# A change to a kernel

A Trainium2 kernel in Tile for eight cores. Each change is traced through the code before it is run; then its result is given, and at the end why.

## The inputs

From the reference program:

~~~python
kernel_name = 'mk_metaformer_d1_conv_nchw256_r2_adef15'
~~~

The reference program's inputs, by name, type and shape, before any split over the cores:

~~~text
x: bfloat16 [16, 128, 32, 32]
L0_conv_W_qkv: bfloat16 [384, 128]
L0_conv_W_out: bfloat16 [128, 128]
L0_conv_b_out: bfloat16 [128]
L0_conv_g_norm: bfloat16 [128]
L0_conv_g_out: bfloat16 [128]
L0_ffn_gate_w: bfloat16 [128, 8]
L0_ffn_gate_b: bfloat16 [8]
L0_ffn_W1: bfloat16 [8, 128, 256]
L0_ffn_b1: bfloat16 [8, 256]
L0_ffn_W2: bfloat16 [8, 256, 128]
L0_ffn_b2: bfloat16 [8, 128]
~~~

## The kernel

This version passes the check below. Lines that stand in the diff are not repeated here, as marked.

~~~python
import numpy as np
from concourse import mybir, bass
from concourse.libnrt import PhysicalAddress, get_dma_mask_from_physical, logical_to_physical_core_id
F32 = mybir.dt.float32
F16 = mybir.dt.float16
BF = mybir.dt.bfloat16
AF = mybir.ActivationFunctionType
OP = mybir.AluOpType
AX = mybir.AxisListType
POOL = mybir.EngineType.Pool
SP = mybir.EngineType.SP
N = 1024
NT = 8
E = 8
SCALE = 32 ** -0.5
CORES = [list(range(8))]
def input_shard_spec():
    return {"x": (("core_a", "core_b", "hbm"), None, None, None)}
def _constants():
# ... lines 20 to 282 stand in the diff
                    mask = get_dma_mask_from_physical(arm.pa.phys, root)
# ... lines 284 to 299 stand in the diff
~~~

## The check

Each version is built for the chip and then run in the instruction-level simulator with its race detector on. The run must end, and the outputs must be finite and agree with the reference within bounds. A version can fail by a data race, a semaphore race, a deadlock, NaN or inf, wrong values, a read of memory that it has not written, or a refusal by the build. The simulator fills memory that was never written with NaN and refuses most reads of bytes that still belong to an earlier tile. Tile gives a tile its slot at its first write; tiles of one tag take their slots in the order in which the code first writes them, while other ready work may be reordered; a deadlock over slots is found when the kernel is built. The race detector takes semaphore waits and drains, with what follows from them, as order. Queue order serves between TensorE's matmuls and transposes, except in the row-tile case below; on another engine it does not order a compute instruction's write after an earlier compute instruction's read, whatever the distance. It also counts as data races, when nothing orders them, two engines on one PSUM bank and 32-partition quadrant, reads included; two matmuls from different row tiles of one tiling mode into one bank and quadrant; and two Pool instructions in which different Q7 cores both read or both write the same 16 partitions, the cores being counted from each operand's start partition. A wait on an engine's compute instruction covers its earlier compute instructions. Most reads of SBUF or PSUM bytes last written under another tensor's name are refused, padding included.

## Change 1, to the kernel above

~~~diff
--- before.py
+++ after.py
@@ -20,263 +20,309 @@
     eye = np.eye(128, dtype=np.float32)
     cen = eye - 1.0 / 128
     head = np.kron(np.eye(4, dtype=np.float32), np.ones((32, 32), np.float32))
-    sel = np.zeros((128, NT, 128), np.float32)
+    ones = np.ones((128, 8), np.float32)
+    first = np.concatenate([cen, eye, ones, head[:, ::32], -eye, head], 1)
+    sel = np.zeros((32, NT, 128), np.float32)
+    hsel = np.zeros((32, NT, 128), np.float32)
     for t in range(NT):
         sel[t, t, :] = 1.0
-    hsel = np.zeros((128, NT, 128), np.float32)
-    for t in range(NT):
         for h in range(4):
             hsel[4 * t + h, t, 32 * h:32 * h + 32] = -1.0
-    ones = np.ones((128, 8), np.float32)
-    return np.concatenate([eye, -eye, cen, head, ones, sel.reshape(128, -1), hsel.reshape(128, -1)], 1).astype(np.float16)
+    second = np.concatenate([sel.reshape(32, -1), hsel.reshape(32, -1)], 1)
+    return first.astype(np.float16), second.astype(np.float16)
 def kernel(tc, ins, outs):
     nc = tc.nc
     x_in, out = ins["x"], outs[0]
     nb = x_in.shape[0]
-    consts_np = _constants()
-    table = nc.inline_tensor(consts_np)
+    c1_np, c2_np = _constants()
+    table1 = nc.inline_tensor(c1_np)
+    table2 = nc.inline_tensor(c2_np)
     out_v = out.rearrange("(r b) c h w -> b c r (h w)", b=nb)
+    HALF = N // 2
+    halves = [slice(0, HALF), slice(HALF, N)]
+    chunks = [(0, 0, 1024), (1, 0, 768), (1, 768, 256)]
     with (
         tc.sbuf_pool(name="cst", bufs=1) as cst,
-        tc.sbuf_pool(name="work", bufs=2) as wk,
-        tc.sbuf_pool(name="hp", bufs=4) as hpool,
-        tc.psum_pool(name="psA", bufs=2) as psA,
-        tc.psum_pool(name="psC", bufs=1) as psC,
-        tc.psum_pool(name="psS", bufs=2) as psS,
+        tc.sbuf_pool(name="work", bufs=4) as wk,
+        tc.sbuf_pool(name="hp", bufs=8) as hpool,
         tc.tile_pool(name="dr", bufs=1, space=bass.MemoryType.DRAM) as dr,
     ):
-        recv = [cst.tile([128, 7, N], BF, name=f"recv{b}") for b in range(nb)]
-        with tc.collective(replica_groups=CORES, shared_outs=[r[:] for r in recv], sems=nb) as cc:
-            xs = []
-            for b in range(nb):
-                xt = cst.tile([128, N], BF, name=f"x{b}")
-                nc.sync.dma_start(out=xt[:], in_=x_in[b].rearrange("c h w -> c (h w)"))
-                xs.append(xt)
-            K = cst.tile([128, consts_np.shape[1]], F16, name="K")
-            nc.scalar.dma_start(out=K[:], in_=table[:])
+        recv = [cst.tile([128, 7, w], BF, name=f"recv{i}") for i, (_, _, w) in enumerate(chunks)]
+        with tc.collective(replica_groups=CORES, shared_outs=[r[:] for r in recv], sems=len(chunks)) as cc:
+            xs = [cst.tile([128, N], BF, name=f"x{b}") for b in range(nb)]
+            xv = [x_in[b].rearrange("c h w -> c (h w)") for b in range(nb)]
+            K = cst.tile([128, c1_np.shape[1]], F16, name="K")
+            K2 = cst.tile([32, c2_np.shape[1]], F16, name="K2")
+            wq = cst.tile([128, 3, 128], BF, name="wq")
+            wo = cst.tile([128, 128], BF, name="wo")
+            gnorm = cst.tile([128, 1], BF, name="gnorm")
+            bout = cst.tile([128, 1], BF, name="bout")
+            gow = cst.tile([8, 128], BF, name="gow")
+            gate = cst.tile([128, E], BF, name="gate")
+            gb = cst.tile([128, E], BF, name="gb")
+            vec = cst.tile([16, 128], BF, name="vec")
+            b2 = cst.tile([E, 128], BF, name="b2")
+            w1 = cst.tile([128, E, 256], BF, name="w1")
+            w2 = cst.tile([128, 2 * E, 128], BF, name="w2")
+            nc.sync.dma_start(out=xs[0][:, halves[0]], in_=xv[0][:, halves[0]])
+            nc.scalar.dma_start(out=K[:, 0:264], in_=table1[:, 0:264])
+            nc.sync.dma_start(out=xs[0][:, halves[1]], in_=xv[0][:, halves[1]])
+            nc.scalar.dma_start(out=wq[:], in_=ins["L0_conv_W_qkv"].rearrange("(j o) c -> o j c", j=3))
+            nc.gpsimd.dma_start(out=gnorm[:], in_=ins["L0_conv_g_norm"][:].unsqueeze(1))
+            nc.sync.dma_start(out=K2[:], in_=table2[:])
+            nc.scalar.dma_start(out=K[:, 264:], in_=table1[:, 264:])
             nc.scalar.preload_act_table_set("natural_log_exp_and_others")
-            eye, neg, cen, head = (K[:, i * 128:(i + 1) * 128] for i in range(4))
-            one1 = K[:, 512:513]
-            hsel = K[:, 1544:1544 + 1024].rearrange("p (t c) -> p t c", t=NT)
-            sel = K[:, 520:520 + 1024].rearrange("p (t c) -> p t c", t=NT)
-            wq = cst.tile([128, 3, 128], BF, name="wq")
-            nc.scalar.dma_start(out=wq[:], in_=ins["L0_conv_W_qkv"].rearrange("(j o) c -> o j c", j=3))
-            vec = cst.tile([19, 128], BF, name="vec")
-            nc.gpsimd.dma_start(out=vec[16:17, :], in_=ins["L0_conv_g_norm"][None, :])
-            nc.gpsimd.dma_start(out=vec[17:18, :], in_=ins["L0_conv_b_out"][None, :])
-            nc.gpsimd.dma_start(out=vec[18:19, :], in_=ins["L0_conv_g_out"][None, :])
-            nc.gpsimd.dma_start(out=vec[0:16, :], in_=ins["L0_ffn_b1"].rearrange("e (j p) -> (e j) p", j=2))
-            wo = cst.tile([128, 128], BF, name="wo")
-            nc.scalar.dma_start(out=wo[:], in_=ins["L0_conv_W_out"][:, :])
-            gow = cst.tile([128, 128], BF, name="gow")
-            nc.gpsimd.dma_start(out=gow[:], in_=ins["L0_conv_g_out"][:].partition_broadcast(128))
-            gate = cst.tile([128, E], BF, name="gate")
+            for h in halves:
+                nc.sync.dma_start(out=xs[1][:, h], in_=xv[1][:, h])
+            nc.sync.dma_start(out=wo[:], in_=ins["L0_conv_W_out"][:, :])
+            nc.gpsimd.dma_start(out=gow[:], in_=ins["L0_conv_g_out"][:].partition_broadcast(8))
+            nc.gpsimd.dma_start(out=bout[:], in_=ins["L0_conv_b_out"][:].unsqueeze(1))
             nc.gpsimd.dma_start(out=gate[:], in_=ins["L0_ffn_gate_w"][:, :])
-            gb = cst.tile([128, E], BF, name="gb")
             nc.gpsimd.dma_start(out=gb[:], in_=ins["L0_ffn_gate_b"][:].partition_broadcast(128))
-            b2 = cst.tile([E, 128], BF, name="b2")
+            nc.gpsimd.dma_start(out=vec[:], in_=ins["L0_ffn_b1"].rearrange("e (j p) -> (e j) p", j=2))
             nc.gpsimd.dma_start(out=b2[:], in_=ins["L0_ffn_b2"][:, :])
-            w1 = cst.tile([128, E, 256], BF, name="w1")
             nc.sync.dma_start(out=w1[:], in_=ins["L0_ffn_W1"].rearrange("e c h -> c e h"))
-            w2 = cst.tile([128, 2 * E, 128], BF, name="w2")
             nc.sync.dma_start(out=w2[:], in_=ins["L0_ffn_W2"].rearrange("e (j p) c -> p (e j) c", j=2))
-            vps = psS.tile([128, 19], F32, name="small")
-            nc.tensor.matmul(vps[:], vec[:], eye[0:19, 0:19], start=True, stop=True)
-            cols = cst.tile([128, 19], F32, name="cols")
-            nc.vector.tensor_copy(cols[:], vps[:])
-            gnorm, bout = cols[:, 16:17], cols[:, 17:18]
-            wps = psA.tile([128, 3, 128], F32, name="A")
-            for j in range(3):
-                nc.tensor.matmul(wps[:, j, :], wq[:, j, :], eye, start=True, stop=True)
-            wT = cst.tile([128, 3, 128], F16, name="wT")
-            nc.vector.tensor_scalar(wT[:], wps[:], gnorm, None, op0=OP.mult)
-            ops = psS.tile([128, 128], F32, name="small")
-            nc.tensor.matmul(ops[:], wo[:], eye, start=True, stop=True)
-            woT = cst.tile([128, 128], F16, name="woT")
-            nc.vector.tensor_copy(woT[:], ops[:])
-            selg = cst.tile([128, NT, 128], F16, name="selg")
-            nc.vector.scalar_tensor_tensor(
-                selg[:], sel, 128 ** 0.5, gow[:].unsqueeze(1).to_broadcast([128, NT, 128]), op0=OP.mult, op1=OP.mult)
-            rpad = cst.tile([128, 128], F16, name="rpad")
-            nc.vector.memset(rpad[:], 0.0)
-            qpad = cst.tile([128, 128], F16, name="qpad")
-            nc.vector.memset(qpad[:], 0.0)
-            biases = cst.tile([128, 3], F32, name="biases")
+            cen, eye, one1, hcol = K[:, 0:128], K[:, 128:256], K[:, 256:257], K[:, 264:268]
+            neg, head = K[:, 268:396], K[:, 396:524]
+            sel = K2[0:8, 0:1024].rearrange("p (t c) -> p t c", t=NT)
+            hsel = K2[:, 1024:2048].rearrange("p (t c) -> p t c", t=NT)
             lnscale = (1.0 / 128 * 1024, 1.0, 1.0 / 128)
             lnbias = (1e-12 / 128 * 1e-6 * 1024, 1e-12, 1e-5)
-            expbias = (0.5 * float(np.log(1024.0)), 0.0, 0.0)
-            ebias = cst.tile([128, 1], F32, name="ebias")
-            nc.vector.memset(ebias[:], expbias[0])
+            biases = cst.tile([128, 4], F32, name="biases")
             for i in range(3):
                 nc.vector.memset(biases[:, i:i + 1], lnbias[i])
-            def rows(dst, sq, kind, lhs):
-                sp = psS.tile([128, NT], F32, name="small")
-                for t in range(NT):
-                    nc.tensor.matmul(sp[:, t:t + 1], sq[:, t * 128:(t + 1) * 128], one1, start=True, stop=True)
-                ln = wk.tile([128, NT], F32, name="ln")
-                nc.scalar.activation(ln[:], sp[:], AF.Ln, scale=lnscale[kind], bias=biases[:, kind:kind + 1])
-                nc.scalar.activation(rpad[:, 0:NT], ln[:], AF.Exp, scale=-0.5, bias=ebias[:] if kind == 0 else 0.0)
-                tp = psS.tile([128, 128], F16, name="small")
-                nc.tensor.transpose(tp[:], rpad[:], eye)
-                rt = wk.tile([128, 128], F16, name="rt")
-                nc.vector.tensor_copy(rt[:], tp[:])
-                for t in range(NT):
-                    nc.tensor.matmul(dst[:, t * 128:(t + 1) * 128], lhs[:, t, :], rt[:], start=True, stop=True)
-            def centred(src):
-                xc = psA.tile([128, N], F32, name="A")
-                for h in range(2):
-                    nc.tensor.matmul(xc[:, h * 512:(h + 1) * 512], cen, src[:, h * 512:(h + 1) * 512], start=True, stop=True)
-                sq = wk.tile([128, N], F16, name="sq")
-                nc.scalar.activation(sq[:], xc[:], AF.Square)
-                return xc, sq
-            x2s, xns, cwbs, cw8s = [], [], [], []
-            def conv(b):
+            nc.vector.memset(biases[:, 3:4], 0.5 * float(np.log(1024.0)))
+            x2s = [cst.tile([128, N], F16, name=f"x2{b}") for b in range(nb)]
+            xns = [cst.tile([128, N], F16, name=f"xn{b}") for b in range(nb)]
+            cwbs = [cst.tile([128, E, N], F16, name=f"cwb{b}") for b in range(nb)]
+            cw8s = [cst.tile([E, N], F16, name=f"cw8{b}") for b in range(nb)]
+            cols = cst.tile([128, 16], F32, name="cols")
+            wT = cst.tile([128, 3, 128], F16, name="wT")
+            woT = cst.tile([128, 128], F16, name="woT")
+            selg = cst.tile([8, NT, 128], F16, name="selg")
+            def weights1(psA):
+                wps = psA.tile([128, 3, 128], F32, name="A")
+                for j in range(3):
+                    nc.tensor.matmul(wps[:, j, :], wq[:, j, :], eye, start=True, stop=True)
+                gf = cst.tile([128, 1], F32, name="gf")
+                nc.vector.tensor_copy(gf[:], gnorm[:])
+                nc.vector.tensor_scalar(wT[:], wps[:], gf[:], None, op0=OP.mult)
+            boutf = cst.tile([128, 1], F32, name="boutf")
+            def weights2(psA):
+                ops = psA.tile([128, 144], F32, name="A")
+                nc.tensor.matmul(ops[:, 0:128], wo[:], eye, start=True, stop=True)
+                nc.tensor.matmul(ops[:, 128:144], vec[:], eye[0:16, 0:16], start=True, stop=True)
+                nc.vector.tensor_copy(woT[:], ops[:, 0:128])
+                nc.vector.tensor_copy(cols[:], ops[:, 128:144])
+                nc.vector.scalar_tensor_tensor(
+                    selg[:], sel, 128 ** 0.5, gow[:].unsqueeze(1).to_broadcast([8, NT, 128]), op0=OP.mult, op1=OP.mult)
+                nc.vector.tensor_copy(boutf[:], bout[:])
+            def conv(b, psA, psS):
                 xt = xs[b]
+                def stats(sq, kind):
+                    sp = psS.tile([128, 136], F32, name="small")
+                    for t in range(NT):
+                        nc.tensor.matmul(sp[:, t:t + 1], sq[t // 4][:, (t % 4) * 128:(t % 4 + 1) * 128], one1, start=True, stop=True)
+                    ln = wk.tile([128, NT], F32, name="ln")
+                    nc.scalar.activation(ln[:], sp[:, 0:NT], AF.Ln, scale=lnscale[kind], bias=biases[:, kind:kind + 1])
+                    r = wk.tile([128, NT], F16, name="r")
+                    nc.scalar.activation(r[:], ln[:], AF.Exp, scale=-0.5, bias=biases[:, 3:4] if kind == 0 else 0.0)
+                    return transpose(sp, r, NT)
+                def transpose(sp, r, n):
+                    nc.tensor.matmul(sp[0:n, 8:136], r[:], eye, start=True, stop=True)
+                    rt = wk.tile([32, 128], F16, name="rt")
+                    nc.vector.tensor_copy(rt[0:n, :], sp[0:n, 8:136])
+                    return rt[0:n, :]
+                def spread(lhs, rt, h):
+                    dst = psA.tile([128, HALF], F32, name="A")
+                    for t in range(4):
+                        nc.tensor.matmul(dst[:, t * 128:(t + 1) * 128], lhs[:, 4 * h + t, :], rt, start=True, stop=True)
+                    return dst
+                def centred(src):
+                    xc, sq = [], []
+                    for h in halves:
+                        p = psA.tile([128, HALF], F32, name="A")
+                        nc.tensor.matmul(p[:], cen, src[:, h], start=True, stop=True)
+                        s = wk.tile([128, HALF], BF, name="sq")
+                        nc.scalar.activation(s[:], p[:], AF.Square)
+                        xc.append(p)
+                        sq.append(s)
+                    return xc, sq
                 xc, sq = centred(xt)
-                xcs = wk.tile([128, N], F16, name="xcs")
-                nc.vector.tensor_copy(xcs[:], xc[:])
-                rb = psA.tile([128, N], F32, name="A")
-                rows(rb, sq, 0, sel)
-                xr = wk.tile([128, N], F16, name="xr")
-                nc.vector.tensor_tensor(xr[:], xcs[:], rb[:], op=OP.mult)
-                qt = psA.tile([128, NT, 4, 32], F32, name="A")
-                for t in range(NT):
-                    nc.tensor.matmul(qt[:, t], xr[:, t * 128:(t + 1) * 128], wT[:, 0, :], start=True, stop=True)
-                nc.vector.tensor_reduce(qpad[:, 0:4 * NT], qt[:].rearrange("p t h d -> p (t h) d"), axis=AX.X, op=OP.max)
-                mp = psS.tile([128, 128], F16, name="small")
-                nc.tensor.transpose(mp[:], qpad[:], eye)
-                mt = wk.tile([128, 128], F16, name="rt")
-                nc.vector.tensor_copy(mt[:], mp[:])
-                qp = psA.tile([128, N], F32, name="A")
-                for t in range(NT):
-                    ts = slice(t * 128, (t + 1) * 128)
-                    nc.tensor.matmul(qp[:, ts], wT[:, 0, :], xr[:, ts], start=True, stop=False)
-                    nc.tensor.matmul(qp[:, ts], hsel[:, t, :], mt[:], start=False, stop=True)
-                eq = wk.tile([128, N], F16, name="eq")
-                nc.scalar.activation(eq[:], qp[:], AF.Exp)
-                kp = psA.tile([128, N], F32, name="A")
-                for h in range(2):
-                    nc.tensor.matmul(kp[:, h * 512:(h + 1) * 512], wT[:, 1, :], xr[:, h * 512:(h + 1) * 512], start=True, stop=True)
+                yield
+                rt = stats(sq, 0)
+                yield
+                xr = []
+                for h in range(2):
+                    rb = spread(sel, rt, h)
+                    t = wk.tile([128, HALF], F16, name="xr")
+                    nc.vector.tensor_tensor(t[:], xc[h][:], rb[:], op=OP.mult)
+                    xr.append(t)
+                yield
+                tile = lambda t: xr[t // 4][:, (t % 4) * 128:(t % 4 + 1) * 128]
+                qm = wk.tile([128, 4 * NT], F16, name="qm")
+                for h in range(2):
+                    qt = psA.tile([128, 4, 4, 32], F32, name="A")
+                    for t in range(4):
+                        nc.tensor.matmul(qt[:, t], tile(4 * h + t), wT[:, 0, :], start=True, stop=True)
+                    nc.vector.tensor_reduce(qm[:, 16 * h:16 * h + 16], qt[:].rearrange("p t h d -> p (t h) d"), axis=AX.X, op=OP.max)
+                sp = psS.tile([128, 136], F32, name="small")
+                mt = transpose(sp, qm, 32)
+                yield
+                mk2 = wk.tile([128, 2], F16, name="mk2")
+                for h in range(2):
+                    kp = psA.tile([128, HALF], F32, name="A")
+                    nc.tensor.matmul(kp[:], wT[:, 1, :], xr[h][:], start=True, stop=True)
+                    nc.vector.tensor_reduce(mk2[:, h:h + 1], kp[:], axis=AX.X, op=OP.max)
                 mk = wk.tile([128, 1], F16, name="mk")
-                nc.vector.tensor_reduce(mk[:], kp[:], axis=AX.X, op=OP.max)
-                kt = psA.tile([128, NT, 128], F32, name="A")
-                for t in range(NT):
-                    nc.tensor.matmul(kt[:, t, :], xr[:, t * 128:(t + 1) * 128], wT[:, 1, :], start=True, stop=False)
-                    nc.tensor.matmul(kt[:, t, :], mk[:].to_broadcast([128, 128]), neg, start=False, stop=True)
-                ek = wk.tile([128, NT, 128], F16, name="ek")
-                nc.scalar.activation(ek[:], kt[:], AF.Exp)
-                vp = psA.tile([128, NT, 128], F32, name="A")
-                for t in range(NT):
-                    nc.tensor.matmul(vp[:, t, :], xr[:, t * 128:(t + 1) * 128], wT[:, 2, :], start=True, stop=True)
-                vt = wk.tile([128, NT, 128], F16, name="vt")
-                nc.scalar.copy(vt[:], vp[:])
-                sp = psA.tile([128, N], F32, name="A")
-                for h in range(2):
-                    nc.tensor.matmul(sp[:, h * 512:(h + 1) * 512], head, eq[:, h * 512:(h + 1) * 512], start=True, stop=True)
-                rq = wk.tile([128, N], F16, name="rq")
+                nc.vector.tensor_tensor(mk[:], mk2[:, 0:1], mk2[:, 1:2], op=OP.max)
+                yield
+                eq = []
+                for h in range(2):
+                    qp = psA.tile([128, HALF], F32, name="A")
+                    for t in range(4):
+                        ts = slice(t * 128, (t + 1) * 128)
+                        nc.tensor.matmul(qp[:, ts], wT[:, 0, :], xr[h][:, ts], start=True, stop=False)
+                        nc.tensor.matmul(qp[:, ts], hsel[:, 4 * h + t, :], mt, start=False, stop=True)
+                    e = wk.tile([128, HALF], F16, name="eq")
+                    nc.scalar.activation(e[:], qp[:], AF.Exp)
+                    eq.append(e)
+                yield
+                sp = psS.tile([128, 168], F32, name="small")
+                for t in range(NT):
+                    nc.tensor.matmul(sp[:, 136 + 4 * t:140 + 4 * t], eq[t // 4][:, (t % 4) * 128:(t % 4 + 1) * 128], hcol, start=True, stop=True)
+                rs = wk.tile([128, 4 * NT], F16, name="rs")
                 with nc.allow_low_precision(reason="fp16 operand of a matmul"):
-                    nc.vector.reciprocal(rq[:], sp[:])
-                qn = wk.tile([128, N], F16, name="qn")
-                nc.vector.tensor_tensor(qn[:], eq[:], rq[:], op=OP.mult)
-                cp = psS.tile([128, 256], F32, name="small")
-                for t in range(NT):
-                    nc.tensor.matmul(cp[:, 0:128], vt[:, t, :], ek[:, t, :], start=(t == 0), stop=(t == NT - 1))
-                kp1 = psS.tile([128, 1], F32, name="small")
-                for t in range(NT):
-                    nc.tensor.matmul(kp1[:], ek[:, t, :], one1, start=(t == 0), stop=(t == NT - 1))
+                    nc.vector.reciprocal(rs[:], sp[:, 136:168])
+                st = transpose(sp, rs, 32)
+                yield
+                ek, vt = [], []
+                for h in range(2):
+                    kt = psA.tile([128, 4, 128], F32, name="A")
+                    for t in range(4):
+                        nc.tensor.matmul(kt[:, t, :], tile(4 * h + t), wT[:, 1, :], start=True, stop=False)
+                        nc.tensor.matmul(kt[:, t, :], mk[:].to_broadcast([128, 128]), neg, start=False, stop=True)
+                    e = wk.tile([128, 4, 128], F16, name="ek")
+                    nc.scalar.activation(e[:], kt[:], AF.Exp)
+                    ek.append(e)
+                yield
+                for h in range(2):
+                    vp = psA.tile([128, 4, 128], F32, name="A")
+                    for t in range(4):
+                        nc.tensor.matmul(vp[:, t, :], tile(4 * h + t), wT[:, 2, :], start=True, stop=True)
+                    v = wk.tile([128, 4, 128], F16, name="vt")
+                    nc.scalar.copy(v[:], vp[:])
+                    vt.append(v)
+                yield
+                qn = []
+                for h in range(2):
+                    rq = spread(hsel, st, h)
+                    t = wk.tile([128, HALF], F16, name="qn")
+                    nc.vector.tensor_tensor(t[:], eq[h][:], rq[:], op=OP.mult)
+                    qn.append(t)
+                yield
+                cp = psS.tile([128, 129], F32, name="small")
+                for t in range(NT):
+                    nc.tensor.matmul(cp[:, 0:128], vt[t // 4][:, t % 4, :], ek[t // 4][:, t % 4, :], start=(t == 0), stop=(t == NT - 1))
+                for t in range(NT):
+                    nc.tensor.matmul(cp[:, 128:129], ek[t // 4][:, t % 4, :], one1, start=(t == 0), stop=(t == NT - 1))
                 ctx = wk.tile([128, 128], F16, name="ctx")
-                nc.vector.scalar_tensor_tensor(ctx[:], cp[:, 0:128], SCALE, head, op0=OP.mult, op1=OP.mult)
+                nc.vector.scalar_tensor_tensor(ctx[:], cp[:, 0:128], -SCALE, head, op0=OP.mult, op1=OP.mult)
                 rk = wk.tile([128, 1], F32, name="rk")
-                nc.vector.reciprocal(rk[:], kp1[:])
+                nc.vector.reciprocal(rk[:], cp[:, 128:129])
+                yield
                 gp = psS.tile([128, 128], F32, name="small")
                 nc.tensor.matmul(gp[:], ctx[:], woT[:], start=True, stop=True)
                 g = wk.tile([128, 128], F16, name="g")
                 nc.vector.tensor_scalar(g[:], gp[:], rk[:], None, op0=OP.mult)
-                yp = psC.tile([128, N], F32, name="acc")
-                for h in range(2):
-                    nc.tensor.matmul(yp[:, h * 512:(h + 1) * 512], g[:], qn[:, h * 512:(h + 1) * 512], start=True, stop=True)
-                sq2 = wk.tile([128, N], F16, name="sq")
-                nc.scalar.activation(sq2[:], yp[:], AF.Square, bias=bout)
-                yb = wk.tile([128, N], F32, name="yb")
-                nc.vector.tensor_scalar(yb[:], yp[:], bout, None, op0=OP.add)
-                ib = psA.tile([128, N], F32, name="A")
-                rows(ib, sq2, 1, selg)
-                z = wk.tile([128, N], F16, name="z")
-                nc.vector.tensor_tensor(z[:], yb[:], ib[:], op=OP.mult)
-                x2 = cst.tile([128, N], F16, name=f"x2{b}")
-                nc.vector.tensor_tensor(x2[:], z[:], xt[:], op=OP.add)
-                x2s.append(x2)
-                xc2, sq3 = centred(x2)
-                xcs2 = wk.tile([128, N], F16, name="xcs")
-                nc.vector.tensor_copy(xcs2[:], xc2[:])
-                rb2 = psA.tile([128, N], F32, name="A")
-                rows(rb2, sq3, 2, sel)
-                xn = cst.tile([128, N], F16, name=f"xn{b}")
-                nc.vector.tensor_tensor(xn[:], xcs2[:], rb2[:], op=OP.mult)
-                xns.append(xn)
+                yield
+                yp, sq = [], []
+                for h in range(2):
+                    y = psA.tile([128, HALF], F32, name="A")
+                    nc.tensor.matmul(y[:], g[:], qn[h][:], start=True, stop=True)
+                    s = wk.tile([128, HALF], BF, name="sq")
+                    nc.scalar.activation(s[:], y[:], AF.Square, bias=boutf[:])
+                    yp.append(y)
+                    sq.append(s)
+                yield
+                rt = stats(sq, 1)
+                yield
+                x2 = x2s[b]
+                for h in range(2):
+                    ib = spread(selg, rt, h)
+                    z = wk.tile([128, HALF], F16, name="z")
+                    nc.vector.scalar_tensor_tensor(z[:], yp[h][:], boutf[:], ib[:], op0=OP.add, op1=OP.mult)
+                    nc.vector.tensor_tensor(x2[:, halves[h]], z[:], xt[:, halves[h]], op=OP.add)
+                yield
+                xc, sq = centred(x2)
+                yield
+                rt = stats(sq, 2)
+                yield
+                xn = xns[b]
+                for h in range(2):
+                    rb = spread(sel, rt, h)
+                    nc.vector.tensor_tensor(xn[:, halves[h]], xc[h][:], rb[:], op=OP.mult)
+                yield
                 lp = psS.tile([128, NT, E], F32, name="small")
                 for t in range(NT):
                     nc.tensor.matmul(lp[:, t, :], xn[:, t * 128:(t + 1) * 128], gate[:], start=True, stop=True)
                 sh = [128, NT, E]
                 lg = wk.tile(sh, F32, name="lg")
                 nc.vector.tensor_tensor(lg[:], lp[:], gb[:].unsqueeze(1).to_broadcast(sh), op=OP.add)
-                m1 = wk.tile([128, NT], F32, name="m1")
-                nc.vector.tensor_reduce(m1[:], lg[:], axis=AX.X, op=OP.max)
+                m8 = wk.tile(sh, F32, name="m8")
+                for t in range(NT):
+                    nc.vector.max(m8[:, t, :], lg[:, t, :])
                 d = wk.tile(sh, F32, name="d")
-                nc.vector.tensor_tensor(d[:], lg[:], m1[:].unsqueeze(2).to_broadcast(sh), op=OP.subtract)
+                nc.vector.tensor_tensor(d[:], lg[:], m8[:, :, 0:1].to_broadcast(sh), op=OP.subtract)
+                yield
                 p = wk.tile(sh, F32, name="p")
                 nc.scalar.activation(p[:], d[:], AF.Exp)
-                d1 = wk.tile(sh, F32, name="d1")
-                nc.vector.tensor_scalar(d1[:], d[:], 0.0, -1e30, op0=OP.is_ge, op1=OP.mult)
-                nc.vector.tensor_tensor(d1[:], d1[:], d[:], op=OP.add)
-                m2 = wk.tile([128, NT], F32, name="m2")
-                nc.vector.tensor_reduce(m2[:], d1[:], axis=AX.X, op=OP.max)
                 top = wk.tile(sh, F32, name="top")
-                nc.vector.tensor_tensor(top[:], d[:], m2[:].unsqueeze(2).to_broadcast(sh), op=OP.is_ge)
+                nc.vector.tensor_tensor(top[:], lg[:], m8[:, :, 1:2].to_broadcast(sh), op=OP.is_ge)
                 s = wk.tile([128, NT], F32, name="s")
                 nc.vector.tensor_reduce(s[:], p[:], axis=AX.X, op=OP.add)
-                rs = wk.tile([128, NT], F32, name="rs")
+                nc.vector.tensor_tensor(top[:], top[:], p[:], op=OP.mult)
+                rs = wk.tile([128, NT], F32, name="rs2")
                 nc.vector.reciprocal(rs[:], s[:])
-                nc.vector.tensor_tensor(top[:], top[:], p[:], op=OP.mult)
-                cw = wk.tile([128, E, NT], F16, name="cw")
-                nc.vector.tensor_tensor(cw[:].rearrange("p e t -> p t e"), top[:], rs[:].unsqueeze(2).to_broadcast(sh), op=OP.mult)
-                ct = psS.tile([64, 128], F16, name="small")
-                nc.tensor.transpose(ct[:], cw[:].rearrange("p e t -> p (e t)"), eye)
-                cs = wk.tile([64, 128], F16, name="cs")
-                nc.vector.tensor_copy(cs[:], ct[:])
+                cw = wk.tile([128, NT, E], F16, name="cw")
+                nc.vector.tensor_tensor(cw[:], top[:], rs[:].unsqueeze(2).to_broadcast(sh), op=OP.mult)
+                yield
                 cd = dr.tile([E, N], F16, name=f"cd{b}")
-                nc.sync.dma_start(out=cd[:].rearrange("e (t p) -> (e t) p", t=NT), in_=cs[:])
-                cwb = cst.tile([128, E, N], F16, name=f"cwb{b}")
+                for h in range(2):
+                    cp = psA.tile([E, HALF], F32, name="A")
+                    for t in range(4):
+                        nc.tensor.matmul(cp[:, t * 128:(t + 1) * 128], cw[:, 4 * h + t, :], eye, start=True, stop=True)
+                    nc.vector.tensor_copy(cw8s[b][:, halves[h]], cp[:])
+                nc.sync.dma_start(out=cd[:], in_=cw8s[b][:])
                 for q in range(4):
                     nc.sync.dma_start(
-                        out=cwb[:, 2 * q:2 * q + 2, :].rearrange("p e n -> p (e n)"),
+                        out=cwbs[b][:, 2 * q:2 * q + 2, :].rearrange("p e n -> p (e n)"),
                         in_=cd[2 * q:2 * q + 2, :].rearrange("e n -> (e n)").partition_broadcast(128))
-                cw8 = cst.tile([E, N], F16, name=f"cw8{b}")
-                nc.sync.dma_start(out=cw8[:], in_=cd[:])
-                cwbs.append(cwb)
-                cw8s.append(cw8)
-            def moe(b):
+            def moe(psH, psC, chunk):
+                b, lo, w = chunk
                 xn, cwb = xns[b], cwbs[b]
-                acc = psC.tile([128, N], F32, name="acc")
+                acc = psC.tile([128, w], F32, name="acc")
+                parts = [slice(o, min(o + 512, w)) for o in range(0, w, 512)]
+                shift = lambda s: slice(lo + s.start, lo + s.stop)
                 for e in range(E):
                     for j in range(2):
-                        hp = psA.tile([128, N], F32, name="A")
-                        for h in range(2):
-                            nc.tensor.matmul(hp[:, h * 512:(h + 1) * 512], w1[:, e, j * 128:(j + 1) * 128],
-                                             xn[:, h * 512:(h + 1) * 512], start=True, stop=True)
-                        hs = hpool.tile([128, N], F16, name="hs")
+                        hp = psH.tile([128, w], F32, name="H")
+                        for s in parts:
+                            nc.tensor.matmul(hp[:, s], w1[:, e, j * 128:(j + 1) * 128], xn[:, shift(s)], start=True, stop=True)
+                        hs = hpool.tile([128, w], F16, name="hs")
                         nc.scalar.activation(hs[:], hp[:], AF.Gelu, bias=cols[:, 2 * e + j:2 * e + j + 1])
-                        hw = hpool.tile([128, N], F16, name="hw")
-                        nc.vector.tensor_tensor(hw[:], hs[:], cwb[:, e, :], op=OP.mult)
-                        for h in range(2):
-                            nc.tensor.matmul(acc[:, h * 512:(h + 1) * 512], w2[:, 2 * e + j, :],
-                                             hw[:, h * 512:(h + 1) * 512], start=(e + j == 0), stop=False)
-                for h in range(2):
-                    nc.tensor.matmul(acc[:, h * 512:(h + 1) * 512], b2[:], cw8s[b][:, h * 512:(h + 1) * 512], start=False, stop=True)
-                o = cst.tile([128, N], BF, name=f"o{b}")
-                nc.vector.tensor_tensor(o[:], acc[:], x2s[b][:], op=OP.add)
+                        hw = hpool.tile([128, w], F16, name="hw")
+                        nc.vector.tensor_tensor(hw[:], hs[:], cwb[:, e, lo:lo + w], op=OP.mult)
+                        for s in parts:
+                            nc.tensor.matmul(acc[:, s], w2[:, 2 * e + j, :], hw[:, s], start=(e + j == 0), stop=False)
+                for s in parts:
+                    nc.tensor.matmul(acc[:, s], b2[:], cw8s[b][:, shift(s)], start=False, stop=True)
+                o = cst.tile([128, w], BF, name=f"o{b}_{lo}")
+                nc.vector.tensor_tensor(o[:], acc[:], x2s[b][:, lo:lo + w], op=OP.add)
                 return o
-            def deliver(b, o):
+            def deliver(i, o):
+                b, lo, w = chunks[i]
                 for arm in tc.SwitchCoreId([POOL], n=512):
                     rank = arm.logical % 8
                     root = logical_to_physical_core_id(arm.logical - rank, arm.node_id_4, trn_type="TRN2")
@@ -284,16 +330,36 @@
                     if rank == 0:
                         base = arm.logical
                         n_in = sum(get_dma_mask_from_physical(logical_to_physical_core_id(base + r, arm.node_id_4, trn_type="TRN2"), root).bit_count() for r in range(1, 8))
-                        cc.wait_entry_barrier(synchronizes=[recv[b][:]])
-                        cc.wait_inc(cc.sems[b], n_in, acquire=[recv[b][:]])
+                        cc.wait_entry_barrier(synchronizes=[recv[i][:]])
+                        cc.wait_inc(cc.sems[i], n_in, acquire=[recv[i][:]])
                         continue
                     to = PhysicalAddress.from_phys(root)
-                    cc.remote_dma(recv[b][:, rank - 1, :], o[:], remote_sem=cc.sems[b], pid=to.pnc,
+                    cc.remote_dma(recv[i][:, rank - 1, :], o[:], remote_sem=cc.sems[i], pid=to.pnc,
                                   routing_id=arm.pa.rid, dma_engine_mask=mask)
                 with tc.If(nc.sync.partition_id() == 0):
-                    nc.sync.dma_start(out=out_v[b, :, 0:1, :], in_=o[:].unsqueeze(1))
-                    nc.sync.dma_start(out=out_v[b, :, 1:8, :], in_=recv[b][:])
-            for b in range(nb):
-                conv(b)
-            for b in range(nb):
-                deliver(b, moe(b))
+                    nc.sync.dma_start(out=out_v[b, :, 0:1, lo:lo + w], in_=o[:].unsqueeze(1))
+                    nc.sync.dma_start(out=out_v[b, :, 1:8, lo:lo + w], in_=recv[i][:])
+            with (
+                tc.psum_pool(name="psA", bufs=6) as psA,
+                tc.psum_pool(name="psS", bufs=2) as psS,
+            ):
+                gens = [conv(b, psA, psS) for b in range(nb)]
+                live = list(gens)
+                step = 0
+                while live:
+                    for g in list(live):
+                        try:
+                            next(g)
+                        except StopIteration:
+                            live.remove(g)
+                    if step == 0:
+                        weights1(psA)
+                    if step == 3:
+                        weights2(psA)
+                    step += 1
+            with (
+                tc.psum_pool(name="psH", bufs=3, reuse_waits="tile") as psH,
+                tc.psum_pool(name="psC", bufs=1, reuse_waits="tile") as psC,
+            ):
+                for i, c in enumerate(chunks):
+                    deliver(i, moe(psH, psC, c))
~~~

### Trace

1. Hunks in order.
   - `_constants`: one table becomes two, `first` [128, 524] and `second` [32, 2048].
   - Pools: `work` bufs 2→4 and `hp` 4→8. PSUM pools move to later `with` blocks. `chunks` has widths 1024, 768 and 256.
   - Collective: `recv` and semaphores are per chunk (three).
   - Loads: `xs` by halves, `K` in two DMAs, `K2`, and direct column loads of `gnorm` and `bout`.
   - `weights1`, `weights2`: PSUM tag "A", writing `wT`, `woT`, `cols`, `selg`, `boutf`.
   - `conv`: a generator over half-width tiles, with tags "A" (6 slots) and "small" (2). The copies `xcs`, `yb`, `xcs2` are removed, and `rpad`/`qpad` padding goes.
   - Gating uses `nc.vector.max`, and `cw8s` is written from PSUM.
   - `moe`, `deliver`: per chunk, tags "H" (3) and "acc" (1).

2. Table columns. `first` is cen 0:128, eye 128:256, ones 256:264, `head[:, ::32]` 264:268, -eye 268:396, head 396:524. The views `cen`, `eye`, `one1`, `hcol`, `neg` and `head` match. The two DMAs 0:264 and 264: cover all 524. In `second`, hsel's last row is 4·7+3 = 31, which fits 32 rows. `sel = K2[0:8, 0:1024]` holds the eight nonzero rows.

3. PSUM space. A [128, 512] F32 tile is 2048 B, one bank, so psA takes 6 banks and psS 2 (largest tile 168·4 = 672 B): 8 in all. In the second block the largest "H" is 1024·4 = 4096 B, two banks, times 3 is 6, plus 2 for "acc": 8. Chunk 768 splits at 512, so no matmul crosses a bank; chunk 256 uses one part.

4. Can tag "A" run out? Trip 0 first-writes two `p` tiles for b0, two for b1, then `wps`: five. Trip 1 takes only "small". At trip 2 the first `rb` takes the sixth slot; the multiply then releases `xc[0]`, and `wps` is released once `wT` is written. The next `rb` has a slot. Around `yp`, both batches hold 4 and `ib` takes the remaining 2; the `z` line releases `yp[h]` as it goes. b1's `ib` follows those releases, so no cycle forms.

5. Tag "small": each `sp`, `cp`, `gp` and `lp` is consumed by the instructions within its own step; two slots serve two batches. Tag "rt" has four slots; each batch keeps one live between its writing step and its spread, and only two batches exist. `xr` is first-written four times in total, filling its four slots exactly.

6. Does the second accumulation group in `cp` destroy the first? `cp[:, 128:129]` begins with `start=(t == 0)`, which clears the bank's bits but not its data. The first group of eight matmuls has ended by then in code order. That order matters because `ek` can be ready before `vt`. The passing `qp` loop had the same exposure, with `start=True` matmuls not dependent on `mt` in one bank after ones that were, so matmuls to one bank of a tile are issued as written.

7. Short contractions: `hsel` has K=32 and `sel` K=8, both at partition 0. They share a bank with K=128 matmuls in `qp`; all start at row 0, so two row tiles of one mode do not meet. The old `acc` already mixed `b2[:]` (K=8) with `w2` (K=128).

8. Layout of the softmax sums: `rs` column 4t+h is the reciprocal of the sum for token tile t and head h. After the transpose, `hsel[4t+h, t, 32h:32h+32] = -1` spreads minus the reciprocal, and `-SCALE` in `ctx` restores the sign.

9. What replaced the copy of the centred input? The old code had `nc.vector.tensor_copy(xcs[:], xc[:])` and multiplied SBUF `xcs` by PSUM `rb`. Now
   `nc.vector.tensor_tensor(t[:], xc[h][:], rb[:], op=OP.mult)`.
   `xc[h]` is `p`, from `psA.tile([128, HALF], F32, name="A")`. `rb` is `dst` from `spread`, also `psA.tile(...)`. Both tensor inputs of one VectorE instruction lie in PSUM, in different banks. The Trainium skill's PSUM page allows a VectorE instruction at most one tensor input from PSUM, and says the second of two is read as zeros on trn2 with no error; pointer scalars do not count, but `rb[:]` is [128, 512], a tensor.

10. Does any line bring one of them to SBUF? Between `centred` and the multiply, `xc` is read only by the Square activation, which writes `sq`, not a copy of `xc`. None closes it.

11. Same form elsewhere: `nc.vector.scalar_tensor_tensor(z[:], yp[h][:], boutf[:], ib[:], ...)` has `yp` and `ib` both from psA, and `nc.vector.tensor_tensor(xn[:, halves[h]], xc[h][:], rb[:], ...)` again. The old code had `yb` and `xcs2` in SBUF here. By contrast `qn` takes `eq` (SBUF) with `rq` (PSUM), `ctx` takes `cp` with SBUF `head`, and `lg` takes `lp` with `gb`: legal.

12. If the instruction were let through with chip behaviour, `rb` would read as 0, so `xr` = 0, every query and key = 0, `z` = 0, and `xn` = 0. The softmax terms become exp(0) = 1, reciprocals stay finite, and gating is from `gb` alone: finite wrong values, not NaN.

13. Remaining places. `weights1` runs after trip 0 and `weights2` after trip 3; `wT` is first needed at trip 3, `woT` and `boutf` later. `vec` loads 16 rows and meets `eye[0:16, 0:16]`. SBUF is roughly 97 KiB `cst`, 43 `wk` and 32 `hp`, well under 208. In `deliver`, each chunk has its own semaphore and `recv`, with `n_in` still counted per chunk.

14. Weighing. The one certain fault is the pair of PSUM tensor operands in three statements, present on every schedule. It breaks a hardware operand rule visible in the operands' memory spaces, so a refusal at build is the likelier first sight; wrong finite values follow if the build lets it through. Slots, banks and tables close. The forecast is a build refusal, with wrong values second.

Verdict before the run: the build refuses it (chance of passing: 17 in 100).

### Result

The version was refused by the build.

~~~text
AssertionError: tensor_tensor: in0 and in1 cannot both be in PSUM; an instruction reads at most one non-scalar input from PSUM (copy one to SBUF first)
~~~

## Trying a fix

Step 9 found the refused form, and step 11 its two repeats: `in0` is `xc[h]` and `in1` is `rb`, both `psA` tiles. A repair must put one in SBUF. Copying `p` in `centred` serves two statements; copying `y` serves the `z` line.

~~~diff
--- before.py
+++ after.py
@@ -147,5 +147,7 @@
                         s = wk.tile([128, HALF], BF, name="sq")
                         nc.scalar.activation(s[:], p[:], AF.Square)
-                        xc.append(p)
+                        c = wk.tile([128, HALF], F16, name="xcs")
+                        nc.vector.tensor_copy(c[:], p[:])
+                        xc.append(c)
                         sq.append(s)
                     return xc, sq
@@ -244,5 +246,7 @@
                     s = wk.tile([128, HALF], BF, name="sq")
                     nc.scalar.activation(s[:], y[:], AF.Square, bias=boutf[:])
-                    yp.append(y)
+                    yb = wk.tile([128, HALF], F32, name="yb")
+                    nc.vector.tensor_copy(yb[:], y[:])
+                    yp.append(yb)
                     sq.append(s)
                 yield
~~~

Each of the three statements then has one PSUM tensor input. Tags "xcs" and "yb" need two slots per batch and have four; they add 4 KiB and 8 KiB, about 184 KiB of 208. The "A" banks are released earlier, so slots only get easier. What remains is a fault hidden behind the refusal: the order of the two groups in `cp`, or the new second-phase pools. These seem less likely than a pass. Chance of passing: 77 in 100.

The patched version passed the check.

The run confirms that the refusal is gone, and that the two new tags, the pools and both `cp` groups pass the check; the patched version was not run on a chip. The patch cures the fault for the check. It gives up the change's saving of the three SBUF copies, now half-width. Copying `dst` inside `spread` would also serve, but would add a copy before `qn`, which needs none.

## Why change 1 failed

A VectorE instruction may take at most one tensor input from PSUM; the Trainium skill's PSUM page gives this rule. Before the change the SBUF copies `xcs`, `yb` and `xcs2` protected the three products. The scalar operand `boutf` in the `z` line does not count, so that line still breaks the rule through `yp[h]` and `ib`.

On a chip. The build refuses this version, so no program exists and nothing reaches a chip.

The trace in hindsight. Step 9 decided it, with steps 10 and 11: both operands traced to `psA`, no line between them copies to SBUF, and the same pairing stands in three statements.

Step 7 is false in "They share a bank with K=128 matmuls in `qp`". Only `hsel` does. `sel` is used to build `selg` and in `spread`, whose `dst` holds only matmuls of one contraction size.

Step 6 inferred from the passing `qp` loop that matmuls into one bank of a tile are issued as written; the patched version keeps the two `cp` groups and passes, which bears this out for the schedule run there. Its pass likewise supports the table, bank, `small`, `rt` and `xr` checks of steps 2, 3 and 5. It does not test the slot count of step 4, because the patched version no longer holds the `p` and `y` slots until the products. The 43 KiB for `wk` in step 13 is high: its tiles, four slots each, add up to about 37.5 KiB before padding, and the conclusion stands. The 184 KiB in the try was built on that figure and is high for the same reason; the total is about 180 KiB. The trace named no second fault, and none showed once the refusal was gone.

To carry over. When a change removes a PSUM-to-SBUF copy to save work, trace every VectorE instruction that read the copy back to the pools of all its tensor inputs, and check that at most one of them is in PSUM; the output and pointer scalars do not count.
